# A change to a kernel

A Trainium2 kernel in Tile. Each change is traced through the code before it is run; then its result is given, and at the end why.

## The kernel

This version passes the check below.

~~~python
from contextlib import ExitStack
import concourse.bass as bass
import concourse.tile as tile
from concourse import mybir
from concourse.bass import ds, ts
from concourse.masks import make_identity
from concourse._compat import with_exitstack
F32 = mybir.dt.float32
I32 = mybir.dt.int32
AF = mybir.ActivationFunctionType
ALU = mybir.AluOpType
AX = mybir.AxisListType
P = 128
H = 32
G = 8
R = H // G
D = 128
HALF = D // 2
THETA = 10000.0
MASKED = -3.0e38
LN_EPS = 1e-5
PRIOR_EPS = 1e-12
SCALING = 2.0
@with_exitstack
def postln_layer_kernel(
    ctx: ExitStack,
    tc: tile.TileContext,
    x: bass.AP,
    Wq: bass.AP,
    bq: bass.AP,
    Wk: bass.AP,
    bk: bass.AP,
    Wv: bass.AP,
    bv: bass.AP,
    Wo: bass.AP,
    bo: bass.AP,
    W_base: bass.AP,
    b_base: bass.AP,
    lora_A: bass.AP,
    lora_B: bass.AP,
    router_W: bass.AP,
    router_b: bass.AP,
    domain_prior: bass.AP,
    active: bass.AP,
    rope: bass.AP,
    out: bass.AP,
):
    nc = tc.nc
    B, S, HID = x.shape
    NT = B * S // P
    TPB = S // P
    KC = HID // P
    E_TOT, RK, _ = lora_A.shape
    O = W_base.shape[0]
    OC = O // P
    EA = active.shape[0]
    EAR = EA * RK
    NU = G * B
    BJ = O // P
    BLK = 32
    QB = P // BLK
    UNIT = S // BLK
    VG = 2
    VN = VG * D
    SCALE = 1.0 / float(D) ** 0.5
    xf = x.flatten_outer_dims()
    outf = out.flatten_outer_dims()
    const = ctx.enter_context(tc.tile_pool(name="const", bufs=1))
    wts = ctx.enter_context(tc.tile_pool(name="wts", bufs=2))
    work = ctx.enter_context(tc.tile_pool(name="work", bufs=2))
    small = ctx.enter_context(tc.tile_pool(name="small", bufs=8))
    ps_q = ctx.enter_context(tc.tile_pool(name="ps_q", bufs=2, space=bass.MemoryType.PSUM))
    ps_k = ctx.enter_context(tc.tile_pool(name="ps_k", bufs=1, space=bass.MemoryType.PSUM))
    ps_sc = ctx.enter_context(tc.tile_pool(name="ps_sc", bufs=2, space=bass.MemoryType.PSUM))
    ps_ctx = ctx.enter_context(tc.tile_pool(name="ps_ctx", bufs=2, space=bass.MemoryType.PSUM))
    ps_wo = ctx.enter_context(tc.tile_pool(name="ps_wo", bufs=1, space=bass.MemoryType.PSUM))
    dram = ctx.enter_context(tc.tile_pool(name="dram", bufs=2, space=bass.MemoryType.DRAM))
    x_sb = const.tile([P, NT, HID], F32, name="x_sb")
    xT = const.tile([P, KC, B * S], F32, name="xT")
    rope_sb = const.tile([P, 2, S], F32, name="rope_sb")
    bqkT = const.tile([P, H + G], F32, name="bqkT")
    bv_bc = const.tile([P, G * D], F32, name="bv_bc")
    wbT = const.tile([P, KC, O], F32, name="wbT")
    arT = const.tile([P, KC, EAR + EA], F32, name="arT")
    bmT = const.tile([EAR + 1, O], F32, name="bmT")
    lp_bc = const.tile([P, EA], F32, name="lp_bc")
    ident = const.tile([P, P], F32, name="ident")
    maskw = const.tile([P, S], F32, name="maskw")
    eps_sb = const.tile([P, 1], F32, name="eps_sb")
    zt = [const.tile([P, QB, TPB - 1 + par, QB, BLK], F32, name=f"zt_{par}") for par in range(2)]
    setup_stack = ExitStack()
    setup = setup_stack.enter_context(tc.tile_pool(name="setup", bufs=1))
    wqk = {}
    wos = {}
    wvs = {}
    def load_k(g):
        wk_g = wts.tile([P, KC, D], F32, tag="wk_g", name=f"wk_{g}")
        nc.sync.dma_start(out=wk_g, in_=Wk[:, ts(g, D)].rearrange("(c p) n -> p c n", p=P))
        wqk["k", g] = wk_g
    def load_q(g, pieces=1):
        wq_g = wts.tile([P, KC, R * D], F32, tag="wq_g", name=f"wq_{g}")
        n = R * D // pieces
        for k in range(pieces):
            nc.sync.dma_start(
                out=wq_g[:, :, ts(k, n)],
                in_=Wq[:, g * R * D + k * n : g * R * D + (k + 1) * n].rearrange("(c p) n -> p c n", p=P))
        wqk["q", g] = wq_g
    def load_wo(g):
        wo_g = wts.tile([P, R, HID], F32, tag="wo_g", name=f"wo_{g}")
        nc.sync.dma_start(out=wo_g, in_=Wo[ts(g, R * D), :].rearrange("(r p) n -> p r n", p=P))
        wos[g] = wo_g
    def load_wv(gg):
        wv_g = wts.tile([P, KC, VN], F32, tag="wv_g", name=f"wv_{gg}")
        nc.sync.dma_start(out=wv_g, in_=Wv[:, ts(gg, VN)].rearrange("(c p) n -> p c n", p=P))
        wvs[gg] = wv_g
    def load_x(t, n):
        nc.sync.dma_start(
            out=x_sb[:, t : t + n, :], in_=xf[t * P : (t + n) * P, :].rearrange("(t p) n -> p t n", p=P))
    make_identity(nc, ident)
    nc.gpsimd.memset(maskw, 0.0)
    tri = setup.tile([P, QB, BLK], F32, name="tri")
    nc.gpsimd.memset(tri, 0.0)
    nc.gpsimd.affine_select(
        out=tri, in_=tri, pattern=[[-BLK, QB], [-1, BLK]], compare_op=ALU.is_ge,
        fill=MASKED, base=0, channel_multiplier=1,
    )
    for r in range(QB):
        nc.gpsimd.tensor_copy(maskw[ts(r, BLK), S - BLK :], tri[ts(r, BLK), r, :])
    nc.gpsimd.memset(eps_sb, LN_EPS)
    for z in zt:
        nc.gpsimd.memset(z, 0.0)
    bqk = setup.tile([H + G, D], F32, name="bqk")
    nc.scalar.dma_start(out=bqk[:H, :], in_=bq.rearrange("(h d) -> h d", d=D))
    nc.scalar.dma_start(out=bqk[H:, :], in_=bk.rearrange("(h d) -> h d", d=D))
    for t in range(TPB):
        load_x(t, 1)
    load_q(0, R)
    load_k(0)
    nc.sync.dma_start(out=rope_sb, in_=rope[:, 2:4, :])
    load_wv(0)
    load_x(TPB, 2)
    load_x(TPB + 2, 2)
    nc.sync.dma_start(out=bv_bc, in_=bv.partition_broadcast(P))
    wb_sb = wts.tile([P, OC, HID], F32, tag="wo_g", name="wb_sb")
    nc.sync.dma_start(out=wb_sb, in_=W_base.rearrange("(c p) n -> p c n", p=P))
    bo_bc = setup.tile([P, HID], F32, name="bo_bc")
    nc.sync.dma_start(out=bo_bc, in_=bo.partition_broadcast(P))
    nc.sync.dma_start(out=bmT[EAR : EAR + 1, :], in_=b_base.rearrange("(a n) -> a n", a=1))
    load_wo(0)
    load_q(1)
    load_k(1)
    load_wv(1)
    act_e = setup.tile([EA, 1], I32, name="act_e")
    act_er = setup.tile([EAR, 1], I32, name="act_er")
    act_p = setup.tile([P, EA], I32, name="act_p")
    act2 = active.rearrange("(a o) -> a o", o=1)
    nc.gpsimd.dma_start(out=act_e, in_=act2)
    for a in range(EA):
        nc.gpsimd.dma_start(out=act_er[ts(a, RK), :], in_=active[a : a + 1].partition_broadcast(RK))
    nc.gpsimd.dma_start(out=act_p, in_=active.partition_broadcast(P))
    lane = setup.tile([P, 1], I32, name="lane")
    nc.gpsimd.iota(lane, pattern=[[0, 1]], base=0, channel_multiplier=1)
    a_act = setup.tile([EAR, HID], F32, name="a_act")
    r_act = setup.tile([EA, HID], F32, name="r_act")
    rb_act = setup.tile([EA, 1], F32, name="rb_act")
    pr_act = setup.tile([EA, 1], F32, name="pr_act")
    b_act = setup.tile([P, EA, BJ * RK], F32, name="b_act")
    def gather_experts():
        def non_negative(idx, n, m, name):
            lift = setup.tile([n, m], I32, name=f"lift_{name}")
            nc.vector.tensor_scalar(lift, idx, 0.0, float(E_TOT), ALU.is_lt, ALU.mult)
            full = setup.tile([n, m], I32, name=f"full_{name}")
            nc.vector.tensor_tensor(full, idx, lift, ALU.add)
            return full
        full_e = non_negative(act_e, EA, 1, "e")
        full_er = non_negative(act_er, EAR, 1, "er")
        full_p = non_negative(act_p, P, EA, "p")
        rank = setup.tile([EAR, 1], I32, name="rank")
        nc.vector.tensor_single_scalar(rank, lane[:EAR, :], RK - 1, op=ALU.bitwise_and)
        idx_a = setup.tile([EAR, 1], I32, name="idx_a")
        row_a = setup.tile([EAR, 1], I32, name="row_a")
        nc.vector.tensor_scalar(row_a, full_er, float(RK), None, ALU.mult)
        nc.vector.tensor_tensor(idx_a, row_a, rank, ALU.add)
        row_b = setup.tile([P, EA], I32, name="row_b")
        nc.vector.tensor_scalar(row_b, full_p, float(P), None, ALU.mult)
        idx_b = setup.tile([P, EA], I32, name="idx_b")
        nc.vector.tensor_tensor(idx_b, row_b, lane.to_broadcast([P, EA]), ALU.add)
        def gather(dst, src, idx):
            nc.gpsimd.indirect_dma_start(
                out=dst, out_offset=None, in_=src,
                in_offset=bass.IndirectOffsetOnAxis(ap=idx, axis=0),
            )
        gather(a_act, lora_A.rearrange("e r n -> (e r) n"), idx_a)
        gather(r_act, router_W, full_e)
        gather(rb_act, router_b.rearrange("(e o) -> e o", o=1), full_e)
        gather(pr_act, domain_prior.rearrange("(e o) -> e o", o=1), full_e)
        for a in range(EA):
            gather(b_act[:, a, :], lora_B.rearrange("e (p j) r -> (e p) (j r)", j=BJ), idx_b[:, a : a + 1])
    def transpose_token_tile(dst, src, pool, tag, copy):
        tp = pool.tile([P, KC, P], F32, tag=tag, name="tp")
        for c in range(KC):
            nc.tensor.transpose(tp[:, c, :], src[:, ts(c, P)], ident)
        copy(dst, tp)
    b_jar = setup.tile([P, BJ, EA, RK], F32, name="b_jar")
    def lora_weights(step):
        if step == 0:
            ta = ps_wo.tile([P, KC, EAR], F32, tag="wo", name="ta")
            for c in range(KC):
                nc.tensor.transpose(ta[:, c, :], a_act[:, ts(c, P)], ident[:EAR, :EAR])
            nc.vector.tensor_copy(arT[:, :, :EAR], ta)
            nc.vector.tensor_copy(b_jar, b_act.rearrange("p a (j r) -> p j a r", r=RK))
        elif step == 1:
            tr = ps_wo.tile([P, KC, EA], F32, tag="wo", name="tr")
            for c in range(KC):
                nc.tensor.transpose(tr[:, c, :], r_act[:, ts(c, P)], ident[:EA, :EA])
            nc.vector.tensor_copy(arT[:, :, EAR:], tr)
        else:
            tbm = ps_wo.tile([EAR, BJ, P], F32, tag="wo", name="tbm")
            for j in range(BJ):
                nc.tensor.transpose(tbm[:, j, :], b_jar[:, j, :, :].rearrange("p a r -> p (a r)"), ident)
            nc.vector.tensor_copy(bmT[:EAR, :].rearrange("k (p j) -> k j p", j=BJ), tbm)
    pr = {}
    def prior_weights(step):
        if step == 0:
            pr_eps = setup.tile([EA, 1], F32, name="pr_eps")
            nc.vector.tensor_scalar(pr_eps, pr_act, PRIOR_EPS, None, ALU.add)
            pr["lp"] = setup.tile([EA, 1], F32, name="lp")
            nc.scalar.activation(pr["lp"], pr_eps, AF.Ln)
        elif step == 1:
            lpb = setup.tile([EA, 1], F32, name="lpb")
            nc.vector.tensor_tensor(lpb, pr["lp"], rb_act, ALU.add)
            ones = setup.tile([EA, P], F32, name="ones")
            nc.vector.memset(ones, 1.0)
            pr["rep"] = setup.tile([EA, P], F32, name="lp_rep")
            nc.vector.tensor_scalar(pr["rep"], ones, lpb, None, ALU.mult)
        else:
            pl = ps_wo.tile([P, EA], F32, tag="wo", name="pl")
            nc.tensor.matmul(pl, lhsT=pr["rep"], rhs=ident[:EA, :EA], start=True, stop=True)
            nc.vector.tensor_copy(lp_bc, pl)
    kT = {}
    qT = {}
    v_sb = {}
    ropes = {}
    psq = {}
    sc = {}
    nmax = {}
    ptile = {}
    rden = {}
    db = {}
    pT = {}
    psc = {}
    ctxT = {}
    pwo = {}
    def unit(u):
        return u // B, u % B
    parts = [(u, i) for u in range(NU) for i in ((2, 3, 0, 1) if u == NU - 1 else range(TPB))]
    def v_mm(gg, t, c, pool, tag):
        if c == 0:
            psq["v", gg, t] = pool.tile([P, VN], F32, tag=tag, name="pv")
        nc.tensor.matmul(
            psq["v", gg, t], lhsT=xT[:, c, ts(t, P)], rhs=wvs[gg][:, c, :], start=(c == 0), stop=(c == KC - 1))
    def v_out(gg, t):
        v_sb[gg, t] = work.tile([P, VN], F32, tag=f"v{t}", name=f"v_{gg}_{t}")
        nc.vector.tensor_tensor(v_sb[gg, t], psq["v", gg, t], bv_bc[:, ts(gg, VN)], ALU.add)
    def proj_mm(key, pool, tag, wt, cols, b, c):
        if c == 0:
            psq[key] = pool.tile([P, S], F32, tag=tag, name="pp")
        nc.tensor.matmul(
            psq[key], lhsT=wt[:, c, cols], rhs=xT[:, c, ts(b, S)], start=(c == 0), stop=(c == KC - 1))
    def rope_step(key, bias_col, part, dst):
        ps = psq[key]
        lo, hi = slice(0, HALF), slice(HALF, P)
        b_ap = bqkT[:, bias_col : bias_col + 1]
        if part == 0:
            ropes[key] = (
                work.tile([P, S], F32, tag="rope1", name="t1"),
                work.tile([P, S], F32, tag="rope2", name="t2"),
            )
        t1, t2 = ropes[key]
        if part == 0:
            nc.vector.scalar_tensor_tensor(t1, ps, b_ap, rope_sb[:, 0, :], ALU.add, ALU.mult)
        elif part == 1:
            nc.vector.scalar_tensor_tensor(
                t2[lo, :], ps[hi, :], b_ap[hi, :], rope_sb[hi, 1, :], ALU.add, ALU.mult)
        else:
            nc.vector.scalar_tensor_tensor(
                t2[hi, :], ps[lo, :], b_ap[lo, :], rope_sb[lo, 1, :], ALU.add, ALU.mult)
            nc.gpsimd.tensor_tensor(
                dst, t1[:].rearrange("p (n s) -> p n s", s=BLK), t2[:].rearrange("p (n s) -> p n s", s=BLK), ALU.add)
    def k_mm(u, c):
        g, b = unit(u)
        proj_mm(("k", u), ps_k, "k", wqk["k", g], slice(0, D), b, c)
    def k_rope(u, part):
        if part == 0:
            kT[u] = work.tile([P, UNIT, BLK], F32, tag="kT", name=f"kT_{u}")
        rope_step(("k", u), H + unit(u)[0], part, kT[u])
    def q_mm(h, c):
        u, r = h // R, h % R
        g, b = unit(u)
        proj_mm(("q", h), ps_q, "q", wqk["q", g], slice(r * D, (r + 1) * D), b, c)
    def q_rope(h, part):
        u, r = h // R, h % R
        if r == 0 and part == 0:
            qT[u] = work.tile([P, UNIT, R, BLK], F32, tag="qT", name=f"qT_{u}")
        rope_step(("q", h), unit(u)[0] * R + r, part, qT[u][:, :, r, :])
    def width(s):
        p, n = divmod(s, QB)
        return p, n, (parts[p][1] * QB + n + 1) * BLK
    def score(s):
        p, n, w = width(s)
        u, i = parts[p]
        sc[s] = ps_sc.tile([P, S], F32, tag="sc", name="sc")
        nc.tensor.matmul(
            sc[s][:, :w], lhsT=qT[u][:, i * QB + n].rearrange("p r s -> p (r s)"),
            rhs=kT[u][:].rearrange("p n s -> p (n s)")[:, :w], start=True, stop=True)
    def masked_max(s):
        w = width(s)[2]
        nmax[s] = small.tile([P, 1], F32, tag="nmax", name="nmax")
        nc.vector.tensor_tensor_reduce(
            sc[s][:, :w], sc[s][:, :w], maskw[:, S - w :], -SCALE, -MASKED, ALU.add, ALU.min, nmax[s])
    def exponentials(s):
        w = width(s)[2]
        ptile[s] = work.tile([P, S], F32, tag="p", name=f"p_{s}", bufs=4)
        rden[s] = small.tile([P, 1], F32, tag="den", name="den")
        nc.scalar.activation(
            ptile[s][:, :w], sc[s][:, :w], AF.Exp, bias=nmax[s], scale=-1.0, accum_out=rden[s])
    def reciprocals(s):
        nc.vector.reciprocal(rden[s], rden[s])
    def normalise(s):
        w = width(s)[2]
        nc.scalar.activation(ptile[s][:, :w], ptile[s][:, :w], AF.Copy, scale=rden[s])
    def blocks_transposed(s):
        p, n, w = width(s)
        i = parts[p][1]
        z, last = zt[i % 2], TPB - 2 + i % 2
        if i:
            nc.vector.transpose(
                z[:, :, last - i : last, n, :].rearrange("p q j s -> p j q s"), ptile[s][:, : i * P])
        nc.vector.transpose(z[:, : n + 1, last, n, :], ptile[s][:, i * P : w])
    def blocks_out(p):
        i = parts[p][1]
        z, last = zt[i % 2], TPB - 2 + i % 2
        db[p] = dram.tile([QB, BLK, R, (i + 1) * P], F32, tag=f"db{i}", name=f"db_{p}")
        for r in range(R):
            nc.sync.dma_start(
                out=db[p][:, :, r, :].rearrange("q t x -> t q x"),
                in_=z[ts(r, BLK), :, last - i : last + 1].rearrange("t q j n s -> t q (j n s)"))
    def blocks_in(p):
        i = parts[p][1]
        pT[p] = work.tile([P, R, (TPB - 1 + i % 2) * P], F32, tag=f"pT{i % 2}", name=f"pT_{p}", bufs=1)
        nc.sync.dma_start(out=pT[p][:, :, : (i + 1) * P], in_=db[p][:].rearrange("q t r x -> (q t) r x"))
    def weigh(p, j):
        u, i = parts[p]
        g, b = unit(u)
        if j == 0:
            psc[p] = ps_ctx.tile([P, R, P], F32, tag="ctx", name="pc")
        nc.tensor.matmul(
            psc[p], lhsT=v_sb[g // VG, b * TPB + j][:, ts(g % VG, D)], rhs=pT[p][:, :, ts(j, P)],
            start=(j == 0), stop=(j == i))
    def context_out(p):
        ctxT[p] = work.tile([P, R, P], F32, tag="ctxT", name=f"ctxT_{p}")
        nc.scalar.copy(ctxT[p], psc[p])
    def wo_mm(p, r):
        u, i = parts[p]
        if r == 0:
            pwo[p] = ps_wo.tile([P, HID], F32, tag="wo", name="po")
        nc.tensor.matmul(
            pwo[p], lhsT=ctxT[p][:, r, :], rhs=wos[unit(u)[0]][:, r, :], start=(r == 0), stop=(r == R - 1))
    def wo_out(p):
        u, i = parts[p]
        t = unit(u)[1] * TPB + i
        nc.vector.tensor_tensor(x_sb[:, t, :], pwo[p], x_sb[:, t, :], ALU.add)
    class Norm:
        def __init__(self, pool, n, name):
            self.mv = pool.tile([P, n, 2], F32, name=f"mv_{name}")
            self.rstd = pool.tile([P, n], F32, name=f"rstd_{name}")
            self.pool = pool
        def stats(self, i, src):
            st = self.pool.tile([P, 6], F32, tag="st", name="st", bufs=2)
            nc.vector.bn_stats(st, src)
            nc.vector.bn_aggr(self.mv[:, i, :], st)
        def root(self, lo, hi):
            nc.scalar.activation(self.rstd[:, lo:hi], self.mv[:, lo:hi, 1], AF.Sqrt, bias=eps_sb)
            nc.vector.reciprocal(self.rstd[:, lo:hi], self.rstd[:, lo:hi])
        def apply(self, i, src):
            nc.vector.tensor_scalar(
                src, src, self.mv[:, i, 0:1], self.rstd[:, i : i + 1], ALU.subtract, ALU.mult)
    class Ffn:
        def __init__(self, name, tiles, pool):
            self.name, self.pool, self.n = name, pool, len(tiles)
            self.where = tiles
            self.tiles = [x_sb[:, t, :] for t in tiles]
            self.norm1 = Norm(pool, self.n, f"a{name}")
            self.norm2 = Norm(pool, self.n, f"f{name}")
            self.xT, self.py, self.y = {}, {}, {}
        def own(self, shape, name):
            return self.pool.tile(shape, F32, name=f"{name}_{self.name}")
        def centre(self, i):
            self.norm1.apply(i, self.tiles[i])
        def transpose(self, i, pool, tag):
            self.xT[i] = self.pool.tile([P, KC, P], F32, tag=f"x1T{self.where[i] % TPB}", name=f"x1T_{self.where[i]}")
            transpose_token_tile(self.xT[i], self.tiles[i], pool, tag, nc.scalar.copy)
        def route(self, i):
            if i == 0:
                self.zl = ps_k.tile([P, self.n, EAR + EA], F32, tag="k", name="zl")
            for c in range(KC):
                nc.tensor.matmul(
                    self.zl[:, i, :], lhsT=self.xT[i][:, c, :], rhs=arT[:, c, :],
                    start=(c == 0), stop=(c == KC - 1))
        def logits(self):
            n = self.n
            self.lg = self.own([P, n, EA], "lg")
            lp_all = lp_bc.unsqueeze(1).to_broadcast([P, n, EA])
            nc.vector.tensor_tensor(self.lg, self.zl[:, :, EAR:], lp_all, ALU.add)
            nmx = self.own([P, n], "nmx")
            nc.vector.tensor_reduce(nmx, self.lg, AX.X, ALU.max, negate=True)
            nc.vector.tensor_tensor(
                self.lg, self.lg, nmx.unsqueeze(2).to_broadcast([P, n, EA]), ALU.add)
        def alphas(self):
            n = self.n
            al = self.own([P, n, EA], "al")
            nc.scalar.activation(al, self.lg, AF.Exp)
            sm = self.own([P, n], "sm")
            nc.vector.tensor_reduce(sm, al, AX.X, ALU.add)
            nc.vector.reciprocal(sm, sm)
            nc.vector.tensor_scalar(sm, sm, SCALING, None, ALU.mult)
            nc.vector.tensor_tensor(al, al, sm.unsqueeze(2).to_broadcast([P, n, EA]), ALU.mult)
            self.zs = self.own([P, n, EA, RK], "zs")
            for i in range(n):
                nc.vector.tensor_tensor(
                    self.zs[:, i],
                    self.zl[:, i, :EAR].rearrange("p (a r) -> p a r", r=RK),
                    al[:, i, :].unsqueeze(2).to_broadcast([P, EA, RK]),
                    ALU.mult,
                )
        def low_rank(self):
            self.zT = self.own([EAR + 1, self.n, P], "zT")
            nc.gpsimd.memset(self.zT[EAR:, :, :], 1.0)
            tz = ps_k.tile([EAR, self.n, P], F32, tag="k", name="tz")
            for i in range(self.n):
                nc.tensor.transpose(tz[:, i, :], self.zs[:, i].rearrange("p a r -> p (a r)"), ident)
            nc.vector.tensor_copy(self.zT[:EAR], tz)
        def base(self, i, c, pool, tag):
            if c == 0:
                self.py[i] = pool.tile([P, O], F32, tag=tag, name="py")
            nc.tensor.matmul(
                self.py[i], lhsT=self.xT[i][:, c, :], rhs=wbT[:, c, :], start=(c == 0), stop=False)
        def finish(self, i):
            nc.tensor.matmul(self.py[i], lhsT=self.zT[:, i, :], rhs=bmT, start=False, stop=True)
            t = self.where[i]
            self.y[i] = self.pool.tile([P, O], F32, tag=f"y{t % TPB}", name=f"y_{t}")
            nc.vector.tensor_tensor(self.y[i], self.py[i], self.tiles[i], ALU.add)
            self.norm2.stats(i, self.y[i])
        def store(self, i):
            self.norm2.apply(i, self.y[i])
            nc.sync.dma_start(out=outf[ts(self.where[i], P), :], in_=self.y[i])
    NP = len(parts)
    T_END = QB * NP
    T_BEGIN = -20
    LAG_CTX = 12
    LAG_WO = 16
    extra = {}
    def put(slot, f):
        extra.setdefault(slot, []).append(f)
    copies = (nc.vector.tensor_copy, nc.scalar.copy)
    for t in range(TPB, NT):
        put(T_BEGIN + 8 + t, lambda t=t: transpose_token_tile(
            xT[:, :, ts(t, P)], x_sb[:, t, :], ps_ctx, "ctx", nc.scalar.copy))
    def v_tile(gg, t, pool, tag):
        for c in range(KC):
            v_mm(gg, t, c, pool, tag)
        v_out(gg, t)
    for t in range(NT):
        put((-18 if t < TPB else -15) + 2 * t, lambda t=t: v_tile(0, t, ps_wo, "wo"))
    put(-4, gather_experts)
    for c in range(OC):
        put(c + 1, lambda c=c: transpose_token_tile(wbT[:, :, ts(c, P)], wb_sb[:, c, :], ps_wo, "wo", nc.scalar.copy))
    for k in range(3):
        put(5 + 2 * k, lambda k=k: prior_weights(k))
        put(10 + 2 * k, lambda k=k: lora_weights(k))
    for t in range(NT):
        put(2 + t, lambda t=t: nc.gpsimd.tensor_tensor(x_sb[:, t, :], x_sb[:, t, :], bo_bc, ALU.add))
    for g in range(2, G):
        put(2 * UNIT * (g - 2) + 11, lambda g=g: (load_q(g), load_k(g)))
    put(6, lambda: load_wo(1))
    for g in range(2, G):
        put(2 * UNIT * (g - 2) + 49, lambda g=g: load_wo(g))
    for gg in range(2, G // VG):
        put(4 * UNIT * (gg - 2) + 16, lambda gg=gg: load_wv(gg))
    def slot(T):
        pc, j = divmod(T - LAG_CTX, QB)
        if not 0 <= pc < NP or j > parts[pc][1]:
            pc = None
        if pc is not None:
            weigh(pc, j)
        h, c = divmod(T + 20, QB)
        if 0 <= h < NU * R and c < 2:
            q_mm(h, 2 * c)
            q_mm(h, 2 * c + 1)
        uk, l = divmod(T + UNIT, UNIT)
        if 0 <= uk < NU and l < KC:
            k_mm(uk, l)
        gv, tv = divmod(2 * (uk - 2) + (l >= 11), NT)
        gv += 1
        new_v = 0 < gv < G // VG and l in (7, 8, 11, 12)
        if new_v:
            for c in range(2):
                v_mm(gv, tv, 2 * (l in (8, 12)) + c, ps_k, "k")
        pw, r = divmod(T - LAG_WO, QB)
        if not 0 <= pw < NP or r < 2:
            pw = None
        if pw is not None:
            wo_mm(pw, 2 * (r - 2))
            wo_mm(pw, 2 * (r - 2) + 1)
        if 0 <= T < T_END:
            score(T)
        if 0 <= T - 3 < T_END:
            normalise(T - 3)
        if 0 <= T - 1 < T_END:
            masked_max(T - 1)
            exponentials(T - 1)
        if 0 <= T - 2 < T_END:
            reciprocals(T - 2)
        if 0 <= T - 4 < T_END:
            blocks_transposed(T - 4)
            if (T - 4) % QB == QB - 1:
                blocks_out((T - 4) // QB)
        if T % QB == 1 and 0 <= T // QB - 2 < NP:
            blocks_in(T // QB - 2)
        if pc is not None and j == parts[pc][1]:
            context_out(pc)
        h, c = divmod(T + 18, QB)
        if 0 <= h < NU * R and c < 3:
            q_rope(h, c)
        if 0 <= uk < NU and KC <= l < KC + 3:
            k_rope(uk, l - KC)
        if new_v and l in (8, 12):
            v_out(gv, tv)
        if pw is not None and r == QB - 1:
            wo_out(pw)
        for f in extra.pop(T, ()):
            f()
    ctx.enter_context(tc.manual_schedule())
    for t in range(TPB):
        transpose_token_tile(xT[:, :, ts(t, P)], x_sb[:, t, :], ps_ctx, "ctx", copies[t % 2])
    tb = ps_wo.tile([P, H + G], F32, tag="wo", name="tb")
    nc.tensor.transpose(tb, bqk, ident[: H + G, : H + G])
    nc.vector.tensor_copy(bqkT, tb)
    T_SETUP = 20
    for T in range(T_BEGIN, T_SETUP):
        slot(T)
    setup_stack.close()
    ffn_pool = ctx.enter_context(tc.tile_pool(name="ffn", bufs=1))
    order = [i for u, i in parts if u == NU - 1]
    f0 = Ffn("0", list(range(TPB)), ffn_pool)
    fa = Ffn("1a", [TPB + i for i in order[:2]], ffn_pool)
    fb = Ffn("1b", [TPB + i for i in order[2:]], ffn_pool)
    E = T_END
    for k in range(TPB):
        put(E - 13 + QB * k, lambda k=k: f0.norm1.stats(k, f0.tiles[k]))
    put(E + 1, lambda: f0.norm1.root(0, TPB))
    for k in range(TPB):
        put(E + 1 + k // 2, lambda k=k: f0.centre(k))
        put(E + 3 + k // 2, lambda k=k: f0.transpose(k, ps_q, "q"))
        put(E + 5, lambda k=k: f0.route(k))
    put(E + 5, f0.logits)
    put(E + 6, f0.alphas)
    banks = ((ps_sc, "sc"), (ps_sc, "sc"), (ps_q, "q"), (ps_q, "q"))
    for k in range(TPB):
        for c in range(KC):
            put(E + 6 + 2 * k + c // 2, lambda k=k, c=c: f0.base(k, c, *banks[k]))
    put(E + 9, f0.low_rank)
    for k in range(TPB):
        put(E + 10 + k // 2 + 2 * (k == TPB - 1), lambda k=k: f0.finish(k))
    for k in range(2):
        put(E + 3 + QB * k, lambda k=k: fa.norm1.stats(k, fa.tiles[k]))
        put(E + 11 + QB * k, lambda k=k: fb.norm1.stats(k, fb.tiles[k]))
        put(E + 10, lambda k=k: fa.centre(k))
        put(E + 12, lambda k=k: fa.transpose(k, ps_ctx, "ctx"))
        put(E + 13, lambda k=k: fa.route(k))
    put(E + 9, lambda: fa.norm1.root(0, 2))
    put(E + 14, fa.logits)
    for T in range(T_SETUP, E + QB + LAG_WO - 4):
        slot(T)
    fb.norm1.root(0, 2)
    fa.alphas()
    for k in range(2):
        fb.centre(k)
    for k in range(2):
        for c in range(KC):
            fa.base(k, c, ps_sc, "sc")
    f0.norm2.root(0, TPB)
    for k in range(TPB):
        f0.store(k)
    for k in range(2):
        fb.transpose(k, ps_ctx, "ctx")
    fa.low_rank()
    for k in range(2):
        fb.route(k)
    fb.logits()
    fb.alphas()
    fb.base(0, 0, ps_q, "q")
    for k in range(2):
        fa.finish(k)
    for c in range(1, KC):
        fb.base(0, c, ps_q, "q")
    fa.norm2.root(0, 2)
    for k in range(2):
        fa.store(k)
    fb.low_rank()
    fb.base(1, 0, ps_q, "q")
    fb.finish(0)
    for c in range(1, KC):
        fb.base(1, c, ps_q, "q")
    fb.norm2.root(0, 1)
    fb.store(0)
    fb.finish(1)
    fb.norm2.root(1, 2)
    fb.store(1)
_INS = [
    'L0_attn_hidden_states', 'L0_attn_Wq', 'L0_attn_bq', 'L0_attn_Wk', 'L0_attn_bk', 'L0_attn_Wv',
    'L0_attn_bv', 'L0_attn_Wo', 'L0_attn_bo', 'L0_ffn_W_base', 'L0_ffn_b_base', 'L0_ffn_lora_A',
    'L0_ffn_lora_B', 'L0_ffn_router_W', 'L0_ffn_router_b', 'L0_ffn_domain_prior', 'L0_ffn_active',
]
_OUTS = [((2, 512, 512), 'float32')]
def _rope_tables(S):
    import numpy as np
    half = np.arange(HALF, dtype=np.float32) / np.float32(HALF)
    inv_freq = np.float32(1.0) / np.float32(THETA) ** half
    ang = (np.arange(S, dtype=np.float32)[None, :] * inv_freq[:, None]).astype(np.float32)
    cos = np.cos(ang.astype(np.float64))
    sin = np.sin(ang.astype(np.float64))
    c = np.concatenate([cos, cos])
    s = np.concatenate([sin, -sin])
    q = 1.0 / np.sqrt(D)
    return np.ascontiguousarray(np.stack([c * q, s * q, c, s], axis=1).astype(np.float32))
def kernel(**inputs):
    import numpy as _np
    import concourse.bacc as _bacc
    import concourse.tile as _tile
    from concourse import mybir as _mybir
    from concourse.bass_utils import run_bass_kernel_spmd as _run
    nc = _bacc.Bacc("TRN2", target_bir_lowering=False, num_devices=1)
    arrays, args = {}, []
    given = [(name, _np.ascontiguousarray(inputs[name])) for name in _INS]
    given.append(("rope_tables", _rope_tables(_OUTS[0][0][1])))
    for name, a in given:
        arrays[f"in_{name}_dram"] = a
        args.append(nc.dram_tensor(f"in_{name}_dram", a.shape, _mybir.dt.from_np(a.dtype), kind="ExternalInput").ap())
    for i, (shape, dtype) in enumerate(_OUTS):
        dt = _mybir.dt.from_np(_np.dtype(dtype))
        args.append(nc.dram_tensor(f"out_{i}_dram", shape, dt, kind="ExternalOutput").ap())
    with _tile.TileContext(nc) as tc:
        postln_layer_kernel(tc, *args)
    r = _run(nc, [arrays], core_ids=[0])
    got = tuple(r.results[0][f"out_{i}_dram"] for i in range(len(_OUTS)))
    return got[0]
~~~

## The check

Each version is built for the chip and then run in the instruction-level simulator with its race detector on. The run must end, and the outputs must be finite and agree with the reference within bounds. A version can fail by a data race, a semaphore race, a deadlock, NaN or inf, wrong values, a read of memory that it has not written, or a refusal by the build. The simulator fills memory that was never written with NaN and refuses most reads of bytes that still belong to an earlier tile. Tile gives a tile its slot at its first write; tiles of one tag take their slots in the order in which the code first writes them, while other ready work may be reordered; a deadlock over slots is found when the kernel is built.

## Change 1, to the kernel above

~~~diff
--- before.py
+++ after.py
@@ -66,21 +66,19 @@
     xf = x.flatten_outer_dims()
     outf = out.flatten_outer_dims()
     const = ctx.enter_context(tc.tile_pool(name="const", bufs=1))
-    wts = ctx.enter_context(tc.tile_pool(name="wts", bufs=2))
+    wow = ctx.enter_context(tc.tile_pool(name="wow", bufs=2))
     work = ctx.enter_context(tc.tile_pool(name="work", bufs=2))
     small = ctx.enter_context(tc.tile_pool(name="small", bufs=8))
-    ps_q = ctx.enter_context(tc.tile_pool(name="ps_q", bufs=2, space=bass.MemoryType.PSUM))
+    ps_q = ctx.enter_context(tc.tile_pool(name="ps_q", bufs=1, space=bass.MemoryType.PSUM))
     ps_k = ctx.enter_context(tc.tile_pool(name="ps_k", bufs=1, space=bass.MemoryType.PSUM))
     ps_sc = ctx.enter_context(tc.tile_pool(name="ps_sc", bufs=2, space=bass.MemoryType.PSUM))
     ps_ctx = ctx.enter_context(tc.tile_pool(name="ps_ctx", bufs=2, space=bass.MemoryType.PSUM))
     ps_wo = ctx.enter_context(tc.tile_pool(name="ps_wo", bufs=1, space=bass.MemoryType.PSUM))
     dram = ctx.enter_context(tc.tile_pool(name="dram", bufs=2, space=bass.MemoryType.DRAM))
     x_sb = const.tile([P, NT, HID], F32, name="x_sb")
-    xT = const.tile([P, KC, B * S], F32, name="xT")
     rope_sb = const.tile([P, 2, S], F32, name="rope_sb")
     bqkT = const.tile([P, H + G], F32, name="bqkT")
     bv_bc = const.tile([P, G * D], F32, name="bv_bc")
-    wbT = const.tile([P, KC, O], F32, name="wbT")
     arT = const.tile([P, KC, EAR + EA], F32, name="arT")
     bmT = const.tile([EAR + 1, O], F32, name="bmT")
     lp_bc = const.tile([P, EA], F32, name="lp_bc")
@@ -88,6 +86,11 @@
     maskw = const.tile([P, S], F32, name="maskw")
     eps_sb = const.tile([P, 1], F32, name="eps_sb")
     zt = [const.tile([P, QB, TPB - 1 + par, QB, BLK], F32, name=f"zt_{par}") for par in range(2)]
+    proj_stack = ExitStack()
+    proj = proj_stack.enter_context(tc.tile_pool(name="proj", bufs=1))
+    wts = proj_stack.enter_context(tc.tile_pool(name="wts", bufs=2))
+    xT = proj.tile([P, KC, B * S], F32, name="xT")
+    xs = proj.tile([P, B, 4, KC // 2, S // 2], F32, name="xs")
     setup_stack = ExitStack()
     setup = setup_stack.enter_context(tc.tile_pool(name="setup", bufs=1))
     wqk = {}
@@ -106,11 +109,11 @@
                 in_=Wq[:, g * R * D + k * n : g * R * D + (k + 1) * n].rearrange("(c p) n -> p c n", p=P))
         wqk["q", g] = wq_g
     def load_wo(g):
-        wo_g = wts.tile([P, R, HID], F32, tag="wo_g", name=f"wo_{g}")
+        wo_g = wow.tile([P, R, HID], F32, tag="wo_g", name=f"wo_{g}")
         nc.sync.dma_start(out=wo_g, in_=Wo[ts(g, R * D), :].rearrange("(r p) n -> p r n", p=P))
         wos[g] = wo_g
     def load_wv(gg):
-        wv_g = wts.tile([P, KC, VN], F32, tag="wv_g", name=f"wv_{gg}")
+        wv_g = wts.tile([P, KC, VN], F32, tag="wv_g", name=f"wv_{gg}", bufs=1)
         nc.sync.dma_start(out=wv_g, in_=Wv[:, ts(gg, VN)].rearrange("(c p) n -> p c n", p=P))
         wvs[gg] = wv_g
     def load_x(t, n):
@@ -134,22 +137,19 @@
     nc.scalar.dma_start(out=bqk[H:, :], in_=bk.rearrange("(h d) -> h d", d=D))
     for t in range(TPB):
         load_x(t, 1)
-    load_q(0, R)
     load_k(0)
+    load_q(0, 2)
+    load_wv(0)
     nc.sync.dma_start(out=rope_sb, in_=rope[:, 2:4, :])
-    load_wv(0)
     load_x(TPB, 2)
     load_x(TPB + 2, 2)
     nc.sync.dma_start(out=bv_bc, in_=bv.partition_broadcast(P))
-    wb_sb = wts.tile([P, OC, HID], F32, tag="wo_g", name="wb_sb")
-    nc.sync.dma_start(out=wb_sb, in_=W_base.rearrange("(c p) n -> p c n", p=P))
     bo_bc = setup.tile([P, HID], F32, name="bo_bc")
     nc.sync.dma_start(out=bo_bc, in_=bo.partition_broadcast(P))
     nc.sync.dma_start(out=bmT[EAR : EAR + 1, :], in_=b_base.rearrange("(a n) -> a n", a=1))
     load_wo(0)
     load_q(1)
     load_k(1)
-    load_wv(1)
     act_e = setup.tile([EA, 1], I32, name="act_e")
     act_er = setup.tile([EAR, 1], I32, name="act_er")
     act_p = setup.tile([P, EA], I32, name="act_p")
@@ -260,7 +260,7 @@
         nc.tensor.matmul(
             psq["v", gg, t], lhsT=xT[:, c, ts(t, P)], rhs=wvs[gg][:, c, :], start=(c == 0), stop=(c == KC - 1))
     def v_out(gg, t):
-        v_sb[gg, t] = work.tile([P, VN], F32, tag=f"v{t}", name=f"v_{gg}_{t}")
+        v_sb[gg, t] = work.tile([P, VN], F32, tag="v", name=f"v_{gg}_{t}", bufs=11)
         nc.vector.tensor_tensor(v_sb[gg, t], psq["v", gg, t], bv_bc[:, ts(gg, VN)], ALU.add)
     def proj_mm(key, pool, tag, wt, cols, b, c):
         if c == 0:
@@ -268,23 +268,20 @@
         nc.tensor.matmul(
             psq[key], lhsT=wt[:, c, cols], rhs=xT[:, c, ts(b, S)], start=(c == 0), stop=(c == KC - 1))
     def rope_step(key, bias_col, part, dst):
-        ps = psq[key]
+        q = psq[key]
         lo, hi = slice(0, HALF), slice(HALF, P)
         b_ap = bqkT[:, bias_col : bias_col + 1]
         if part == 0:
-            ropes[key] = (
-                work.tile([P, S], F32, tag="rope1", name="t1"),
-                work.tile([P, S], F32, tag="rope2", name="t2"),
-            )
+            ropes[key] = wts.tile([P, S], F32, tag="t1", name="t1"), wts.tile([P, S], F32, tag="t2", name="t2")
         t1, t2 = ropes[key]
         if part == 0:
-            nc.vector.scalar_tensor_tensor(t1, ps, b_ap, rope_sb[:, 0, :], ALU.add, ALU.mult)
+            nc.vector.scalar_tensor_tensor(t1, q, b_ap, rope_sb[:, 0, :], ALU.add, ALU.mult)
         elif part == 1:
             nc.vector.scalar_tensor_tensor(
-                t2[lo, :], ps[hi, :], b_ap[hi, :], rope_sb[hi, 1, :], ALU.add, ALU.mult)
+                t2[lo, :], q[hi, :], b_ap[hi, :], rope_sb[hi, 1, :], ALU.add, ALU.mult)
         else:
             nc.vector.scalar_tensor_tensor(
-                t2[hi, :], ps[lo, :], b_ap[lo, :], rope_sb[lo, 1, :], ALU.add, ALU.mult)
+                t2[hi, :], q[lo, :], b_ap[lo, :], rope_sb[lo, 1, :], ALU.add, ALU.mult)
             nc.gpsimd.tensor_tensor(
                 dst, t1[:].rearrange("p (n s) -> p n s", s=BLK), t2[:].rearrange("p (n s) -> p n s", s=BLK), ALU.add)
     def k_mm(u, c):
@@ -294,15 +291,71 @@
         if part == 0:
             kT[u] = work.tile([P, UNIT, BLK], F32, tag="kT", name=f"kT_{u}")
         rope_step(("k", u), H + unit(u)[0], part, kT[u])
-    def q_mm(h, c):
-        u, r = h // R, h % R
+    CH = KC // 2
+    TH = S // 2
+    ws = {}
+    halves = {}
+    def x_sums(b):
+        bl = [[xT[:, CH * k : CH * (k + 1), b * S + a * TH : b * S + (a + 1) * TH] for a in range(2)] for k in range(2)]
+        t1, t2, t3, t4 = (xs[:, b, k] for k in range(4))
+        nc.vector.tensor_tensor(t1, bl[0][1], bl[0][0], ALU.subtract)
+        nc.vector.tensor_tensor(t2, bl[1][1], t1, ALU.subtract)
+        nc.vector.tensor_tensor(t3, bl[1][1], bl[0][1], ALU.subtract)
+        nc.vector.tensor_tensor(t4, bl[1][0], t2, ALU.subtract)
+    def w_block(g, k, head, c_half):
+        return wqk["q", g][:, CH * c_half : CH * (c_half + 1), ts(2 * k + head, D)]
+    def w_sums(g, k):
+        w = ws[g, k] = proj.tile([P, 4, CH, D], F32, tag=f"ws{k}", name=f"ws_{g}_{k}")
+        a11, a12, a21, a22 = (w_block(g, k, h, c) for h in range(2) for c in range(2))
+        nc.gpsimd.tensor_tensor(w[:, 0], a21, a22, ALU.add)
+        nc.gpsimd.tensor_tensor(w[:, 1], w[:, 0], a11, ALU.subtract)
+        nc.gpsimd.tensor_tensor(w[:, 2], a11, a21, ALU.subtract)
+        nc.gpsimd.tensor_tensor(w[:, 3], a12, w[:, 1], ALU.subtract)
+    def product(ps, wt, xt, start):
+        for c in range(CH):
+            nc.tensor.matmul(
+                ps, lhsT=wt[:, c, :], rhs=xt[:, c, :], start=start and c == 0, stop=c == CH - 1,
+                skip_group_check=True)
+    def q_products(u, k, step):
         g, b = unit(u)
-        proj_mm(("q", h), ps_q, "q", wqk["q", g], slice(r * D, (r + 1) * D), b, c)
-    def q_rope(h, part):
-        u, r = h // R, h % R
-        if r == 0 and part == 0:
+        key = u, k
+        w = ws[g, k]
+        x1, x2 = (xT[:, CH * c : CH * (c + 1), ts(b, S)] for c in range(2))
+        if step == 0:
+            halves[key] = {n: ps_q.tile([P, TH], F32, tag=n, name=n) for n in ("qx", "qy")}
+            product(halves[key]["qx"], w_block(g, k, 0, 0), x1[:, :, :TH], True)
+        elif step == 6:
+            halves[key]["qz"] = ps_wo.tile([P, TH], F32, tag="wo", name="qz")
+            product(halves[key]["qz"], w_block(g, k, 0, 1), x2[:, :, :TH], True)
+        elif step == 1:
+            product(halves[key]["qy"], w[:, 0], xs[:, b, 0], True)
+        elif step == 2:
+            product(halves[key]["qx"], w[:, 1], xs[:, b, 1], False)
+        elif step == 3:
+            product(halves[key]["qx"], w[:, 2], xs[:, b, 2], False)
+        elif step == 4:
+            product(halves[key]["qx"], w_block(g, k, 1, 1), xs[:, b, 3], False)
+        else:
+            product(halves[key]["qy"], w[:, 3], x2[:, :, TH:], False)
+    def q_copy(u, k, name):
+        part = halves[u, k][name] = proj.tile([P, TH], F32, tag=name, name=name)
+        nc.scalar.copy(part, halves[u, k]["qx"])
+    def q_sum(u, k, step):
+        key = u, k
+        z = halves[key]
+        if step == 0:
+            psq["q", u, 2 * k] = proj.tile([P, S], F32, tag="raw0", name="q0", bufs=2)
+            nc.vector.tensor_tensor(psq["q", u, 2 * k][:, :TH], z["qz"], z["p1"], ALU.add)
+        elif step == 2:
+            psq["q", u, 2 * k + 1] = proj.tile([P, S], F32, tag="raw1", name="q1")
+            nc.vector.tensor_tensor(psq["q", u, 2 * k + 1][:, TH:], z["qy"], z["u3"], ALU.add)
+            nc.scalar.copy(psq["q", u, 2 * k + 1][:, :TH], z["qx"])
+        else:
+            nc.vector.tensor_tensor(psq["q", u, 2 * k][:, TH:], z["qy"], z["u2"], ALU.add)
+    def q_rope(u, r, part):
+        if r == 1 and part == 0:
             qT[u] = work.tile([P, UNIT, R, BLK], F32, tag="qT", name=f"qT_{u}")
-        rope_step(("q", h), unit(u)[0] * R + r, part, qT[u][:, :, r, :])
+        rope_step(("q", u, r), unit(u)[0] * R + r, part, qT[u][:, :, r, :])
     def width(s):
         p, n = divmod(s, QB)
         return p, n, (parts[p][1] * QB + n + 1) * BLK
@@ -456,7 +509,7 @@
             nc.sync.dma_start(out=outf[ts(self.where[i], P), :], in_=self.y[i])
     NP = len(parts)
     T_END = QB * NP
-    T_BEGIN = -20
+    T_BEGIN = -24
     LAG_CTX = 12
     LAG_WO = 16
     extra = {}
@@ -464,45 +517,52 @@
         extra.setdefault(slot, []).append(f)
     copies = (nc.vector.tensor_copy, nc.scalar.copy)
     for t in range(TPB, NT):
-        put(T_BEGIN + 8 + t, lambda t=t: transpose_token_tile(
+        put(T_BEGIN + 3 + t, lambda t=t: transpose_token_tile(
             xT[:, :, ts(t, P)], x_sb[:, t, :], ps_ctx, "ctx", nc.scalar.copy))
+    put(T_BEGIN + 11, lambda: x_sums(1))
     def v_tile(gg, t, pool, tag):
         for c in range(KC):
             v_mm(gg, t, c, pool, tag)
         v_out(gg, t)
-    for t in range(NT):
-        put((-18 if t < TPB else -15) + 2 * t, lambda t=t: v_tile(0, t, ps_wo, "wo"))
+    for t in range(TPB):
+        put(T_BEGIN + 1 + 2 * t, lambda t=t: v_tile(0, t, ps_wo, "wo"))
+        put(T_BEGIN + 11 + 2 * t, lambda t=t: v_tile(0, TPB + t, ps_wo, "wo"))
+        if t < 3:
+            put(1 + 4 * t, lambda t=t: v_tile(1, t, ps_wo, "wo"))
+    put(-5, lambda: load_wv(1))
     put(-4, gather_experts)
-    for c in range(OC):
-        put(c + 1, lambda c=c: transpose_token_tile(wbT[:, :, ts(c, P)], wb_sb[:, c, :], ps_wo, "wo", nc.scalar.copy))
     for k in range(3):
         put(5 + 2 * k, lambda k=k: prior_weights(k))
-        put(10 + 2 * k, lambda k=k: lora_weights(k))
+        put(11 + 2 * k, lambda k=k: lora_weights(k))
     for t in range(NT):
         put(2 + t, lambda t=t: nc.gpsimd.tensor_tensor(x_sb[:, t, :], x_sb[:, t, :], bo_bc, ALU.add))
+    for g in range(1, G):
+        for k in range(R // 2):
+            put(2 * UNIT * (g - 1) + 8 * k, lambda g=g, k=k: w_sums(g, k))
     for g in range(2, G):
-        put(2 * UNIT * (g - 2) + 11, lambda g=g: (load_q(g), load_k(g)))
+        put(2 * UNIT * (g - 2) + 7, lambda g=g: (load_q(g), load_k(g)))
     put(6, lambda: load_wo(1))
     for g in range(2, G):
         put(2 * UNIT * (g - 2) + 49, lambda g=g: load_wo(g))
     for gg in range(2, G // VG):
-        put(4 * UNIT * (gg - 2) + 16, lambda gg=gg: load_wv(gg))
+        put(4 * UNIT * (gg - 1) + 30, lambda gg=gg: load_wv(gg))
     def slot(T):
         pc, j = divmod(T - LAG_CTX, QB)
         if not 0 <= pc < NP or j > parts[pc][1]:
             pc = None
         if pc is not None:
             weigh(pc, j)
-        h, c = divmod(T + 20, QB)
-        if 0 <= h < NU * R and c < 2:
-            q_mm(h, 2 * c)
-            q_mm(h, 2 * c + 1)
+        uq, step = divmod(T + 24, UNIT)
+        kq, step = divmod(step, 8)
+        now = 0 <= uq < NU
+        if now and step in (0, 1, 2, 4, 5, 6):
+            q_products(uq, kq, (0, 1, 2, None, 3, 4, 5)[step])
         uk, l = divmod(T + UNIT, UNIT)
-        if 0 <= uk < NU and l < KC:
+        if 0 < uk < NU and l < KC:
             k_mm(uk, l)
-        gv, tv = divmod(2 * (uk - 2) + (l >= 11), NT)
+        gv, tv = divmod(2 * (uk - 3) + (l >= 11), NT)
         gv += 1
-        new_v = 0 < gv < G // VG and l in (7, 8, 11, 12)
+        new_v = 0 < gv < G // VG and l in (7, 8, 11, 12) and (gv > 1 or tv >= 3)
         if new_v:
             for c in range(2):
                 v_mm(gv, tv, 2 * (l in (8, 12)) + c, ps_k, "k")
@@ -514,6 +574,8 @@
             wo_mm(pw, 2 * (r - 2) + 1)
         if 0 <= T < T_END:
             score(T)
+        if now and step == 0:
+            q_products(uq, kq, 6)
         if 0 <= T - 3 < T_END:
             normalise(T - 3)
         if 0 <= T - 1 < T_END:
@@ -529,9 +591,14 @@
             blocks_in(T // QB - 2)
         if pc is not None and j == parts[pc][1]:
             context_out(pc)
-        h, c = divmod(T + 18, QB)
-        if 0 <= h < NU * R and c < 3:
-            q_rope(h, c)
+        if now and step in (0, 2, 4):
+            q_copy(uq, kq, ("p1", "u2", "u3")[step // 2])
+        if now and step in (1, 5, 7):
+            q_sum(uq, kq, step // 2)
+        ur, sr = divmod(T + 24 - 6, UNIT)
+        kr, sr = divmod(sr, 8)
+        if 0 <= ur < NU and sr < 6:
+            q_rope(ur, 2 * kr + (sr < 3), sr % 3)
         if 0 <= uk < NU and KC <= l < KC + 3:
             k_rope(uk, l - KC)
         if new_v and l in (8, 12):
@@ -543,29 +610,43 @@
     ctx.enter_context(tc.manual_schedule())
     for t in range(TPB):
         transpose_token_tile(xT[:, :, ts(t, P)], x_sb[:, t, :], ps_ctx, "ctx", copies[t % 2])
+    x_sums(0)
     tb = ps_wo.tile([P, H + G], F32, tag="wo", name="tb")
     nc.tensor.transpose(tb, bqk, ident[: H + G, : H + G])
     nc.vector.tensor_copy(bqkT, tb)
+    for k in range(R // 2):
+        w_sums(0, k)
+    for c in range(KC):
+        k_mm(0, c)
     T_SETUP = 20
     for T in range(T_BEGIN, T_SETUP):
         slot(T)
     setup_stack.close()
+    T_PROJ = T_END - 19
+    for T in range(T_SETUP, T_PROJ):
+        slot(T)
+    proj_stack.close()
     ffn_pool = ctx.enter_context(tc.tile_pool(name="ffn", bufs=1))
+    wb_sb = ffn_pool.tile([P, OC, HID], F32, name="wb_sb")
+    nc.sync.dma_start(out=wb_sb, in_=W_base.rearrange("(c p) n -> p c n", p=P))
+    wbT = ffn_pool.tile([P, KC, O], F32, name="wbT")
     order = [i for u, i in parts if u == NU - 1]
     f0 = Ffn("0", list(range(TPB)), ffn_pool)
     fa = Ffn("1a", [TPB + i for i in order[:2]], ffn_pool)
     fb = Ffn("1b", [TPB + i for i in order[2:]], ffn_pool)
     E = T_END
+    for c in range(OC):
+        put(T_PROJ + 2 + c, lambda c=c: transpose_token_tile(wbT[:, :, ts(c, P)], wb_sb[:, c, :], ps_k, "k", nc.scalar.copy))
     for k in range(TPB):
         put(E - 13 + QB * k, lambda k=k: f0.norm1.stats(k, f0.tiles[k]))
     put(E + 1, lambda: f0.norm1.root(0, TPB))
     for k in range(TPB):
         put(E + 1 + k // 2, lambda k=k: f0.centre(k))
-        put(E + 3 + k // 2, lambda k=k: f0.transpose(k, ps_q, "q"))
+        put(E + 3 + k // 2, lambda k=k: f0.transpose(k, ps_q, ("qx", "qy")[k % 2]))
         put(E + 5, lambda k=k: f0.route(k))
     put(E + 5, f0.logits)
     put(E + 6, f0.alphas)
-    banks = ((ps_sc, "sc"), (ps_sc, "sc"), (ps_q, "q"), (ps_q, "q"))
+    banks = ((ps_sc, "sc"), (ps_sc, "sc"), (ps_q, "qx"), (ps_q, "qy"))
     for k in range(TPB):
         for c in range(KC):
             put(E + 6 + 2 * k + c // 2, lambda k=k, c=c: f0.base(k, c, *banks[k]))
@@ -580,7 +661,7 @@
         put(E + 13, lambda k=k: fa.route(k))
     put(E + 9, lambda: fa.norm1.root(0, 2))
     put(E + 14, fa.logits)
-    for T in range(T_SETUP, E + QB + LAG_WO - 4):
+    for T in range(T_PROJ, E + QB + LAG_WO - 4):
         slot(T)
     fb.norm1.root(0, 2)
     fa.alphas()
@@ -599,19 +680,19 @@
         fb.route(k)
     fb.logits()
     fb.alphas()
-    fb.base(0, 0, ps_q, "q")
+    fb.base(0, 0, ps_q, "qx")
     for k in range(2):
         fa.finish(k)
     for c in range(1, KC):
-        fb.base(0, c, ps_q, "q")
+        fb.base(0, c, ps_q, "qx")
     fa.norm2.root(0, 2)
     for k in range(2):
         fa.store(k)
     fb.low_rank()
-    fb.base(1, 0, ps_q, "q")
+    fb.base(1, 0, ps_q, "qy")
     fb.finish(0)
     for c in range(1, KC):
-        fb.base(1, c, ps_q, "q")
+        fb.base(1, c, ps_q, "qy")
     fb.norm2.root(0, 1)
     fb.store(0)
     fb.finish(1)
~~~

### Trace

1. Hunks in order.
 - Pools: `wow` (2 buffers) takes tag `wo_g`; `ps_q` goes to `bufs=1`; `xT` moves to a new pool `proj`; `xs` is added; `wts` goes into `proj_stack`; `wbT` leaves `const`.
 - Loads: `wv_g` gets `bufs=1`; `wb_sb` and `load_wv(1)` leave the prologue.
 - `v_out`: one tag `v` with 11 buffers.
 - `rope_step`: tags `t1`, `t2` in `wts`; `q` may lie in SBUF.
 - New `x_sums`, `w_sums`, `product`, `q_products`, `q_copy`, `q_sum`: a seven-product form of the Q projection, in tags `qx`, `qy` and `wo`.
 - Schedule: `T_BEGIN = -24`, moved puts, new conditions in `slot`.
 - `k_mm(0, c)` runs before the loop; `proj_stack.close()` comes at `T_PROJ`; `wb_sb`, `wbT` go to `ffn`; the tail uses `qx`/`qy`.

2. Sizes: KC=4, CH=2, S=512, TH=256, UNIT=16, NU=16, NP=64, T_END=256, T_PROJ=237. PSUM: `qx` 1, `qy` 1, `k` 1, `sc` 2, `ctx` 2, `wo` 1, which makes 8 banks. `qz` shares `wo`. PSUM fits exactly.

3. SBUF in bytes per partition, at its peak while `setup` is open.
 - `const`: 16384+4096+160+4096+2048+512+2048+14336 = 43680, plus small tiles.
 - `wow` 16384.
 - `work`: 11264 (`v`) + 4096 + 16384 + 8192 + 6144 + 8192 + 4096 = 58368.
 - `proj`: 16384+16384+8192+3072+4096+2048 = 50176.
 - `wts`: 4096+16384+4096+4096+4096 = 32768.
 - `setup`: 512+512+2048+2048+2048+512+512 = 8192.
 The sum is 209568. The Trainium skill gives about 208 KiB usable, so about 3,300 remain. Tiles that depend on EAR need 48·EAR+16·EA, and the one-column tiles about 1.2 KB if padded to 32 bytes. EAR=32 with EA=4 needs 1600 and fits; EAR=64 would not. EA and RK are not printed, so this stays a risk without a finding.

4. Is the algebra right? With a = weights by (head, K half) and b = x by (K half, token half): S1=a21+a22, S2=S1−a11, S3=a11−a21, S4=a12−S2; T1=b12−b11, T2=b22−T1, T3=b22−b12, and `t4` = b21−T2. `qx` holds a11·b11 (saved as `p1`), then adds S2·T2 (`u2`), S3·T3 (`u3`) and a22·t4, giving C21. `qy` holds S1·T1, later plus S4·b22. `q_sum` forms C11=qz+p1 at step 1. At step 5 it forms C22=qy+u3, before S4·b22 joins at step 6, and copies C21 from `qx` after the step-5 product. At step 7 it forms C12=qy+u2. All four match Winograd's form.

5. Does reading `qx` between products break accumulation? Only the first `product` has `start` true, and each tile has its bank alone. The PSUM page of the Trainium skill says that a matmul without the first flag adds where the bit is set, that ScalarE and VectorE do not change the bits, and that a synchronised mid-group read is allowed. Tile orders the ACT copy at step 0 against the step-2 matmul by dependence on the tile. This closes.

6. Does `qz` deadlock on the single `wo` slot? It is written at T≡0 mod 8 and read by `q_sum` at T≡1. `wo_mm` runs at T≡2,3 mod 4 and `wo_out` at T≡3. Extras run last in a slot: `v_tile` at −23…−17, −13…−7, 1, 5, 9; `prior_weights(2)` at 9; `lora_weights` at 11, 13, 15. All are odd slots, and those at T≡1 mod 8 follow `q_sum`. No user of `wo` opens while `qz` is live.

7. Raw Q tiles. With s=T+24−16u, rope of r=1 runs at s=6–8, r=0 at 9–11, r=3 at 14–16, r=2 at 17–19. `q1` is complete at s=5 and `q0` at s=7. `raw1` is rewritten at s=13, after 8. `raw0` is opened at s=1, 9, 17 with two slots; the s=17 write reuses the slot last read at s=11. `p1` lives 0–1, `u2` 2–7, `u3` 4–5, each below the period of 8. `qT[u]` is first written at T=16u−16; the last score of u−2 is at 16u−17. The last rope write is at 16u−5, before the score at 16u. This closes.

8. Rope temporaries: `k_rope` falls at s=12–14 and the r=3 Q rope begins at s=14. Two generations are live and two slots exist; the r=0 generation ended at s=11. The half-swapped operations read q, bias and table all at partition 64 (or all at 0), so the SBUF inputs share a quadrant.

9. Weight lifetimes. `w_sums(g,k)` runs at 32(g−1)+8k. The previous sums are last read at 32(g−1)−2+8k and the new ones first at 32(g−1)+9+8k. `load_q(g)` at 32(g−2)+7 follows the last raw read of g−2 at 32(g−2)+5 and the K read at +3. For g=2, the first read is `w_sums(2,0)` at 32, long after the load at 7. These close. Operands of `w_sums` are SBUF only, legal for GpSimd.

10. V with one `wv_g` slot. Group 0 tiles end at T=−7; `load_wv(1)` is at −5. Group 1 matmuls end at T=92, the load is at 94 and first use at 103. Group 2 ends at 156, with load at 158 and use at 167. The skipped tiles tv=0..2 of gv=1 are made at 1, 5, 9.

11. Is 11 enough for `v`? Write 11, v(1,3), at T=60 needs v(0,0), last weighed at 12+44=56. Write 12 at 72 needs v(0,1), freed at 57. Write 15 at 92 needs v(0,4), freed at 72. Write 19, v(2,3), at 124 needs v(1,0), freed at 120. Write 27, v(3,3), at 188 needs v(2,0), freed at 184. Readers also follow writers: v(1,4) is written at 72 and weighed from 92. No circular wait.

12. `k_mm(0)` before the loop holds `ps_k` until its rope at −12…−10; no V tile takes that bank until T=59. `load_k(0)` and the b=0 part of `xT` precede it. For batch 1, `xT` is written at −17…−14, `x_sums(1)` runs at −13, and the first use of its sums is at −7.

13. After `proj_stack.close()` at 237: the last Q product is at 230, Q sum at 231, Q rope at 235, K rope at 230, and V earlier. No closed tile is read. `wb_sb` is loaded before its transposes at 239–242 in `ps_k`, free since the K rope; `zl` follows at 261. The tail's `qx`/`qy` uses alternate, each freed by `finish` or a copy before the next tile.

14. Ranking: no data hazard, slot cycle or wrong term was found. The riskiest access is `qy` at step 5, which must exclude S4·b22; the step map `(0, 1, 2, None, 3, 4, 5)[step]`, placing that product at step 6, closes it. The remaining doubt is the SBUF total of step 3, which turns on unprinted EA and RK. The forecast is a pass.

Verdict before the run: it passes the check (chance of passing: 80 in 100).

### Result

The version passed the check. It also gave the right result on a Trainium2 chip.

## Why change 1 passed

A near version deadlocked:

~~~text
DeadlockException: Deadlock detected!
Tile tbm_841 (needed by I-842, InstMatmult from kernel.py::220) is waiting for a slot of tag 'wo' of pool 'ps_wo' (bufs=1); all of that tag's slots are held by qz_825.
If the tiles on a line above must be live at the same time, raise bufs= for their tag or give some of them another tag.
  line 734, in kernel: with _tile.TileContext(nc) as tc:
~~~

From that version to this one:

~~~diff
--- before.py
+++ after.py
@@ -534,5 +534,5 @@
     for k in range(3):
         put(5 + 2 * k, lambda k=k: prior_weights(k))
-        put(12 + 2 * k, lambda k=k: lora_weights(k))
+        put(11 + 2 * k, lambda k=k: lora_weights(k))
     for t in range(NT):
         put(2 + t, lambda t=t: nc.gpsimd.tensor_tensor(x_sb[:, t, :], x_sb[:, t, :], bo_bc, ALU.add))
@@ -623,5 +623,5 @@
         slot(T)
     setup_stack.close()
-    T_PROJ = UNIT * NU - 3
+    T_PROJ = T_END - 19
     for T in range(T_SETUP, T_PROJ):
         slot(T)
~~~

The new Q projection opens `qz` in `ps_wo`, tag `wo`, which has one slot. `q_products(uq, kq, 6)` writes it at inner step 0, where T is a multiple of 8. Its only reader is `q_sum` at step 1, in the next slot. Extras run last in a slot, so any `wo` tile put at a multiple of 8 is written between that write and that read.

`put(11 + 2 * k, lambda k=k: lora_weights(k))` gives T = 11, 13 and 15, clear of the live intervals 8–9 and 16–17.

The near version used `12 + 2 * k`: 12, 14 and 16. At 16, `qz` is live and `lora_weights(2)` opens `tbm`. The first `tbm` transpose needs the slot, but the read that frees it belongs to slot 17, later in the manual order. The message names this pair: `tbm_841`, needed by an `InstMatmult`, waits for `wo`, held by `qz_825`.

The rule comes from the message and the code: with `bufs=1`, a new tile cannot be written before the held tile's last read. The other differing line, `T_PROJ`, moves the pool close from 253 to 237; the message does not involve it. The near version was never built into a program. The passing version also gave the right result on a chip.

The trace in hindsight. The forecast was right. Step 6 decided it: "All are odd slots, and those at T≡1 mod 8 follow `q_sum`" recounts correctly, with `qz` live from T≡0 to T≡1, and it closes the interval in which the near version fails. The recount covers the 209568-byte sum, the eight PSUM banks, the seven-product algebra, the weight and rope lifetimes, and the `v` slots, numbered from zero. Step 14 ranked `qy` at step 5 as riskiest; that order is correct, but the near run broke on the `wo` slot. Step 3 rested on unprinted EA and RK; the successful build settles that the SBUF total fits.

To carry over. When a change puts a new tile into a one-slot PSUM tag under a manual schedule, list every slot in which that tag is opened and check that none falls between the new tile's write and its last read, counting the order inside a slot.
